# Two-layer cross-attention kernel: start-up order, delayed second output save, and a reworked last batch

A Trainium2 kernel in raw Bass, reviewed for correctness before it was run.

## The reference

~~~python
import numpy as np
import jax
import jax.numpy as jnp
def _softmax(x, axis=-1):
    return jax.nn.softmax(x, axis=axis)
def _gelu(x):
    return jax.nn.gelu(x, approximate=True)
def _silu(x):
    return jax.nn.silu(x)
def _sigmoid(x):
    return jax.nn.sigmoid(x)
def _layernorm(x, axis=-1, eps=1e-05):
    m = jnp.mean(x, axis=axis, keepdims=True)
    v = jnp.var(x, axis=axis, keepdims=True)
    return (x - m) / jnp.sqrt(v + eps)
def _scatter_add(tgt, idx, src, axis=0):
    return tgt.at[idx].add(src)
def _segment_sum(src, seg, n):
    return jax.ops.segment_sum(src, seg, n)
kernel_name = 'mk_xattn_seq_d2_seqx_r4_2575f5'
def setup_inputs(seed: int=0):
    np.random.seed(seed)
    _w = jnp.asarray
    def _rec_inputs():
        import jax
        import jax.numpy as jnp
        _rk = jax.random.key(seed)
        x = -0.000125 + 0.9999 * jax.random.normal(jax.random.fold_in(_rk, 1), (16, 256, 512), jnp.float32)
        _lenS = 256 - jax.random.randint(jax.random.fold_in(_rk, 7), (16,), 0, max(1, 256 // 4) + 1, jnp.int32)
        _lenS2 = 256 - jax.random.randint(jax.random.fold_in(_rk, 8), (16,), 0, max(1, 256 // 4) + 1, jnp.int32)
        _ctx_2048P = jax.random.normal(jax.random.fold_in(_rk, 11), (16, 16, 512), jnp.float32)
        _ctx_2048c = jax.random.dirichlet(jax.random.fold_in(_rk, 511), 0.3 * jnp.ones((16,), jnp.float32), (16, 256))
        _ctx_2048t = jnp.einsum('bsk,bkd->bsd', _ctx_2048c, _ctx_2048P)
        _ctx_2048t = _ctx_2048t * jax.lax.rsqrt(jnp.mean(jnp.square(_ctx_2048t)) + 1e-12) * 0.953939
        ctx_2048 = -1.52775e-05 + 0.999936 * (_ctx_2048t + 0.3 * jax.random.normal(jax.random.fold_in(_rk, 611), (16, 256, 512), jnp.float32))
        return (x, ctx_2048)
    x, ctx_2048 = _rec_inputs()
    def _L0_xattn_setup():
        import jax, jax.numpy as jnp
        import numpy as np
        B, C, CI, N = (16, 256, 128, 512)
        EPS = 1e-05
        def _conv1x1(w, b, x):
            return jnp.einsum('oc,bcn->bon', w, x) + b[None, :, None]
        key = jax.random.key(seed)
        ks = jax.random.split(key, 14)
        s = 0.02
        return {'x': jax.random.normal(ks[0], (B, C, N), jnp.float32), 'x_2': jax.random.normal(ks[1], (B, C, N), jnp.float32), 'theta_w': jax.random.normal(ks[2], (CI, C), jnp.float32) * s, 'theta_b': jax.random.normal(ks[3], (CI,), jnp.float32) * s, 'phi_w': jax.random.normal(ks[4], (CI, C), jnp.float32) * s, 'phi_b': jax.random.normal(ks[5], (CI,), jnp.float32) * s, 'g_w': jax.random.normal(ks[6], (CI, C), jnp.float32) * s, 'g_b': jax.random.normal(ks[7], (CI,), jnp.float32) * s, 'w_w': jax.random.normal(ks[8], (C, CI), jnp.float32) * s, 'w_b': jax.random.normal(ks[9], (C,), jnp.float32) * s, 'bn_gamma': jax.random.normal(ks[10], (C,), jnp.float32), 'bn_beta': jax.random.normal(ks[11], (C,), jnp.float32), 'bn_mean': jax.random.normal(ks[12], (C,), jnp.float32), 'bn_var': jax.random.uniform(ks[13], (C,), jnp.float32, 0.5, 1.5)}
    _L0_xattn_all = _L0_xattn_setup()
    _L0_xattn_in = {k: v for k, v in _L0_xattn_all.items() if k in ('theta_w', 'theta_b', 'phi_w', 'phi_b', 'g_w', 'g_b', 'w_w', 'w_b', 'bn_gamma', 'bn_beta', 'bn_mean', 'bn_var')}
    del _L0_xattn_all
    def _L1_xattn_setup():
        import jax, jax.numpy as jnp
        import numpy as np
        B, C1, C2, N = (8, 256, 256, 512)
        D = C2 // 8
        key = jax.random.key(seed)
        ks = jax.random.split(key, 8)
        s1 = 1.0 / np.sqrt(C1)
        s2 = 1.0 / np.sqrt(C2)
        return {'x1': jax.random.normal(ks[0], (B, C1, N), jnp.float32), 'x2': jax.random.normal(ks[1], (B, C2, N), jnp.float32), 'Wq': jax.random.uniform(ks[2], (D, C1), jnp.float32, -s1, s1), 'bq': jax.random.uniform(ks[3], (D,), jnp.float32, -s1, s1), 'Wk': jax.random.uniform(ks[4], (D, C2), jnp.float32, -s2, s2), 'bk': jax.random.uniform(ks[5], (D,), jnp.float32, -s2, s2), 'Wv': jax.random.uniform(ks[6], (C1, C2), jnp.float32, -s2, s2), 'bv': jax.random.uniform(ks[7], (C1,), jnp.float32, -s2, s2)}
    _L1_xattn_all = _L1_xattn_setup()
    _L1_xattn_in = {k: v for k, v in _L1_xattn_all.items() if k in ('Wq', 'bq', 'Wk', 'bk', 'Wv', 'bv')}
    del _L1_xattn_all
    return {'x': x, 'ctx_2048': ctx_2048, 'L0_xattn_theta_w': _L0_xattn_in['theta_w'], 'L0_xattn_theta_b': _L0_xattn_in['theta_b'], 'L0_xattn_phi_w': _L0_xattn_in['phi_w'], 'L0_xattn_phi_b': _L0_xattn_in['phi_b'], 'L0_xattn_g_w': _L0_xattn_in['g_w'], 'L0_xattn_g_b': _L0_xattn_in['g_b'], 'L0_xattn_w_w': _L0_xattn_in['w_w'], 'L0_xattn_w_b': _L0_xattn_in['w_b'], 'L0_xattn_bn_gamma': _L0_xattn_in['bn_gamma'], 'L0_xattn_bn_beta': _L0_xattn_in['bn_beta'], 'L0_xattn_bn_mean': _L0_xattn_in['bn_mean'], 'L0_xattn_bn_var': _L0_xattn_in['bn_var'], 'L1_xattn_Wq': _L1_xattn_in['Wq'], 'L1_xattn_bq': _L1_xattn_in['bq'], 'L1_xattn_Wk': _L1_xattn_in['Wk'], 'L1_xattn_bk': _L1_xattn_in['bk'], 'L1_xattn_Wv': _L1_xattn_in['Wv'], 'L1_xattn_bv': _L1_xattn_in['bv']}
def reference(x, ctx_2048, L0_xattn_theta_w, L0_xattn_theta_b, L0_xattn_phi_w, L0_xattn_phi_b, L0_xattn_g_w, L0_xattn_g_b, L0_xattn_w_w, L0_xattn_w_b, L0_xattn_bn_gamma, L0_xattn_bn_beta, L0_xattn_bn_mean, L0_xattn_bn_var, L1_xattn_Wq, L1_xattn_bq, L1_xattn_Wk, L1_xattn_bk, L1_xattn_Wv, L1_xattn_bv):
    import jax
    import jax.numpy as jnp
    def _L0_xattn_ref(x, x_2, theta_w, theta_b, phi_w, phi_b, g_w, g_b, w_w, w_b, bn_gamma, bn_beta, bn_mean, bn_var):
        import jax, jax.numpy as jnp
        import numpy as np
        B, C, CI, N = (16, 256, 128, 512)
        EPS = 1e-05
        def _conv1x1(w, b, x):
            return jnp.einsum('oc,bcn->bon', w, x) + b[None, :, None]
        g_x = _conv1x1(g_w, g_b, x_2).transpose(0, 2, 1)
        theta_x = _conv1x1(theta_w, theta_b, x).transpose(0, 2, 1)
        phi_x = _conv1x1(phi_w, phi_b, x_2)
        W = jnp.einsum('bnc,bcm->bnm', theta_x, phi_x) / phi_x.shape[-1]
        y = jnp.einsum('bnm,bmc->bnc', W, g_x).transpose(0, 2, 1)
        wy = _conv1x1(w_w, w_b, y)
        inv_std = jax.lax.rsqrt(bn_var + EPS)
        wy = bn_gamma[None, :, None] * (wy - bn_mean[None, :, None]) * inv_std[None, :, None] + bn_beta[None, :, None]
        return wy + x
    def _L1_xattn_ref(x1, x2, Wq, bq, Wk, bk, Wv, bv):
        import jax, jax.numpy as jnp
        import numpy as np
        B, C1, C2, N = (8, 256, 256, 512)
        D = C2 // 8
        q = jnp.einsum('bcn,dc->bnd', x1, Wq) + bq
        k = jnp.einsum('bcn,dc->bdn', x2, Wk) + bk[:, None]
        v = jnp.einsum('bcn,dc->bdn', x2, Wv) + bv[:, None]
        attn = jax.nn.softmax(jnp.einsum('bnd,bdm->bnm', q, k), axis=2)
        attn_out = jnp.einsum('bcm,bnm->bcn', v, attn)
        return attn_out + x1
    x = _L0_xattn_ref(x, ctx_2048, L0_xattn_theta_w, L0_xattn_theta_b, L0_xattn_phi_w, L0_xattn_phi_b, L0_xattn_g_w, L0_xattn_g_b, L0_xattn_w_w, L0_xattn_w_b, L0_xattn_bn_gamma, L0_xattn_bn_beta, L0_xattn_bn_mean, L0_xattn_bn_var)
    x = _L1_xattn_ref(x, ctx_2048, L1_xattn_Wq, L1_xattn_bq, L1_xattn_Wk, L1_xattn_bk, L1_xattn_Wv, L1_xattn_bv)
    return x
_drawn_inputs = setup_inputs
def setup_inputs(seed=0):
    import zlib
    import numpy as np
    out = dict(_drawn_inputs(seed))
    spreads = {}
    factors = {'L0_xattn_theta_w': 3.266,
     'L0_xattn_theta_b': 8.0,
     'L0_xattn_phi_w': 3.147,
     'L0_xattn_phi_b': 8.0,
     'L0_xattn_g_w': 3.456,
     'L0_xattn_g_b': 8.0,
     'L0_xattn_w_w': 3.179,
     'L0_xattn_w_b': 4.075,
     'L1_xattn_bk': 64.0,
     'L1_xattn_bv': 2.824,
     'L1_xattn_bq': 7.213}
    for name, (base, spread) in spreads.items():
        noise = np.random.default_rng([zlib.crc32(name.encode()), seed]).standard_normal(out[name].shape)
        drawn = base * np.exp(spread * noise) if base else spread * noise
        out[name] = jnp.asarray(drawn.astype(out[name].dtype))
    for name, factor in factors.items():
        out[name] = (out[name] * factor).astype(out[name].dtype)
    return out
~~~

## The kernel before

This version passed the check below.

~~~python
from collections import namedtuple
from contextlib import ExitStack
import concourse.bass as bass
from concourse import mybir
P = 128
F32 = mybir.dt.float32
F32R = mybir.dt.float32r
ALU = mybir.AluOpType
ACT = mybir.ActivationFunctionType
AX_X = mybir.AxisListType.X
EPS = 1e-5
COL_THETA_B, COL_BQ, COL_BK, COL_BV, COL_WB, COL_GAMMA, COL_BETA, COL_MEAN, COL_VAR = 0, 1, 2, 3, 5, 7, 9, 11, 13
COLS = 15
class Batch(namedtuple("Batch", "pair parity")):
    def number(self):
        return self.pair * 2 + self.parity
    def plus(self, n):
        both = self.parity + n
        return Batch(self.pair + both // 2, both % 2)
def count(batch, per_batch, done):
    return batch.number() * per_batch + done
def xattn_kernel(nc, x, ctx, w_pgv, w_pack_a, w_pack_b, CI, D, out):
    B, C, N = x.shape
    A_COLS, B_COLS = w_pack_a.shape[1], w_pack_b.shape[1]
    CK, NT, REP = C // P, N // P, P // D
    PG = 2 * CI
    assert CI == P and N == 512 and PG + C == 512 and REP == NT and B % 2 == 0
    x_rows = x.rearrange("b (k p) n -> b p k n", p=P)
    ctx_rows = ctx.rearrange("b (k p) n -> b p k n", p=P)
    out_rows = out.rearrange("b (k p) n -> b k p n", p=P)
    with ExitStack() as stack:
        def sb(name, shape, dt=F32):
            return stack.enter_context(nc.sbuf_tensor(name, shape, dt))
        def ps(name):
            return stack.enter_context(nc.psum_tensor(name, [P, 512], F32))
        def sem(name):
            return stack.enter_context(nc.semaphore(name))
        s_ps = [ps(f"s_ps{j}") for j in range(NT)]
        pv_ps = [ps(f"pv_ps{c}") for c in range(CK)]
        ring_ps = [ps(f"ring_ps{r}") for r in range(2)]
        k_ps = pv_ps[0]
        q_ps, q_st_ps = s_ps[2], s_ps[3]
        RING = ["pgv0", "pgv1", "pgv2", "pgv3", "theta", "mt", "t1", "wy0", "wy1"]
        def bank(batch, item):
            return ring_ps[(batch.parity * len(RING) + RING.index(item)) % 2]
        pack_a = sb("pack_a", [P, A_COLS])
        pack_b = sb("pack_b", [P, B_COLS])
        def views(pack, widths):
            ends = [sum(widths[:n + 1]) for n in range(len(widths))]
            return [pack[:, end - width:end] for end, width in zip(ends, widths)]
        wk, bpg, ident, vec = views(pack_a, (CK * D, PG, P, COLS))
        wtheta_raw, ww_raw, wq = views(pack_b, (CK * CI, CK * CI, CK * D))
        wk, wq, wtheta_raw, ww_raw = (w.rearrange("p (k n) -> p k n", k=CK) for w in (wk, wq, wtheta_raw, ww_raw))
        pgv_raw = sb("pgv_raw", [P, CK, 512])
        pgv_wh = sb("pgv_wh", [P, CK, 512], F32R)
        pgv_wl = sb("pgv_wl", [P, CK, 512], F32R)
        wtheta_h = sb("wtheta_h", [P, CK, CI], F32R)
        wtheta_l = sb("wtheta_l", [P, CK, CI], F32R)
        ww_scaled = sb("ww_scaled", [P, CK, CI])
        ww = sb("ww", [P, C])
        stack_sel = {(w, part): sb(f"sel_{w}_{part}", [P, NT, REP, D], F32R) for w in "qk" for part in "hl"}
        STACK_GROUPS = {("q", "h"): (0, 1), ("q", "l"): (2, 3), ("k", "h"): (0, 2), ("k", "l"): (1, 3)}
        bn = sb("bn", [P, 8, CK])
        bn_shift = sb("bn_shift", [P, CK])
        x_sb = [sb(f"x_sb{p}", [P, CK, N]) for p in range(2)]
        ctx_sb = [sb(f"ctx_sb{p}", [P, CK, N]) for p in range(2)]
        ctx_h = [sb(f"ctx_h{p}", [P, CK, N], F32R) for p in range(2)]
        ctx_l = [sb(f"ctx_l{p}", [P, CK, N], F32R) for p in range(2)]
        x_h = sb("x_h", [P, CK, N], F32R)
        x_l = sb("x_l", [P, CK, N], F32R)
        phig = sb("phig", [P, NT, PG])
        theta_h = sb("theta_h", [P, N], F32R)
        theta_l = sb("theta_l", [P, N], F32R)
        mt = sb("mt", [P, CI])
        t1_h = sb("t1_h", [P, C], F32R)
        t1_l = sb("t1_l", [P, C], F32R)
        x1 = [sb(f"x1_{p}", [P, CK, N]) for p in range(2)]
        v_h = [sb(f"v_h{p}", [P, NT, C], F32R) for p in range(2)]
        v_l = [sb(f"v_l{p}", [P, NT, C], F32R) for p in range(2)]
        k_h, k_l = sb("k_h", [P, P], F32R), sb("k_l", [P, P], F32R)
        q_h, q_l = sb("q_h", [P, P], F32R), sb("q_l", [P, P], F32R)
        k_st, q_st = sb("k_st", [P, N], F32R), sb("q_st", [P, N], F32R)
        negmax = sb("negmax", [P, NT])
        rowsum = sb("rowsum", [P, NT])
        rowinv = sb("rowinv", [P, NT])
        probs = sb("probs", [P, NT, N])
        pt_h = sb("pt_h", [P, NT, N], F32R)
        pt_l = sb("pt_l", [P, NT, N], F32R)
        out_sb = [sb(f"out_sb{p}", [P, CK, N]) for p in range(2)]
        pack_a_loaded, pack_b_loaded = sem("pack_a_loaded"), sem("pack_b_loaded")
        pgv_loaded = sem("pgv_loaded")
        ctx_loaded = [sem(f"ctx_loaded{p}") for p in range(2)]
        x_loaded = [sem(f"x_loaded{p}") for p in range(2)]
        stored = [sem(f"stored{p}") for p in range(2)]
        bn_steps, std_ready = sem("bn_steps"), sem("std_ready")
        ww_scaled_done, ww_ready, ww_saved = sem("ww_scaled_done"), sem("ww_ready"), sem("ww_saved")
        weights_split, sel_steps = sem("weights_split"), sem("sel_steps")
        SEL_STEPS = 3 * len(stack_sel)
        ctx_h_done, ctx_l_done = sem("ctx_h_done"), sem("ctx_l_done")
        x_h_done, x_l_done = sem("x_h_done"), sem("x_l_done")
        k_ready, pgv_ready, theta_ready, mt_ready = sem("k_ready"), sem("pgv_ready"), sem("theta_ready"), sem("mt_ready")
        t1_ready, wy_ready, q_ready = sem("t1_ready"), sem("wy_ready"), sem("q_ready")
        k_st_ready, q_st_ready = sem("k_st_ready"), sem("q_st_ready")
        s_ready, pt_ready, pv_ready = sem("s_ready"), sem("pt_ready"), sem("pv_ready")
        kh_saved, vh_saved, thetah_saved, mt_saved = sem("kh_saved"), sem("vh_saved"), sem("thetah_saved"), sem("mt_saved")
        t1h_saved, qh_saved, exp_done, probs_done_act = sem("t1h_saved"), sem("qh_saved"), sem("exp_done"), sem("probs_done_act")
        k_st_saved, q_st_saved = sem("k_st_saved"), sem("q_st_saved")
        pth_saved = sem("pth_saved")
        pgv_saved, x1_saved, negmax_done, rowinv_done = sem("pgv_saved"), sem("x1_saved"), sem("negmax_done"), sem("rowinv_done")
        ptl_saved, out_saved, probs_done_dve = sem("ptl_saved"), sem("out_saved"), sem("probs_done_dve")
        kl_saved, ql_saved, thetal_saved, t1l_saved = sem("kl_saved"), sem("ql_saved"), sem("thetal_saved"), sem("t1l_saved")
        block = stack.enter_context(nc.Block())
        def run_slots(eng, slot):
            slot(Batch(-1, 1), True, False)
            slot(Batch(0, 0), True, True)
            slot(Batch(0, 1), True, True)
            with eng.Fori(1, B // 2 - 1) as pair:
                slot(Batch(pair, 0), True, True)
                slot(Batch(pair, 1), True, True)
            slot(Batch(B // 2 - 1, 0), True, True)
            slot(Batch(B // 2 - 1, 1), False, True)
        def is_at_least(batch, n):
            return batch.number() >= n if isinstance(batch.pair, int) else True
        def is_at_most(batch, n):
            return batch.number() <= n if isinstance(batch.pair, int) else n >= B - 3
        @block.sync
        def _(sp):
            sp.dma_start(ctx_sb[0][:], ctx_rows[0]).then_inc(ctx_loaded[0], 16)
            sp.dma_start(pack_a[:], w_pack_a).then_inc(pack_a_loaded, 16)
            sp.dma_start(x_sb[0][:], x_rows[0]).then_inc(x_loaded[0], 16)
            sp.dma_start(ctx_sb[1][:], ctx_rows[1]).then_inc(ctx_loaded[1], 16)
            sp.dma_start(x_sb[1][:], x_rows[1]).then_inc(x_loaded[1], 16)
            def slot(b, layer0, layer1):
                if not layer1:
                    return
                n, p = b.number(), b.parity
                if is_at_most(b, B - 3):
                    sp.wait_ge(ctx_h_done, count(b, 1, 1))
                    sp.wait_ge(ctx_l_done, count(b, 1, 1))
                    sp.wait_ge(k_ready, count(b, 1, 1))
                    sp.dma_start(ctx_sb[p][:], ctx_rows[n + 2]).then_inc(ctx_loaded[p], 16)
                    sp.wait_ge(x1_saved, count(b, CK, CK))
                    sp.dma_start(x_sb[p][:], x_rows[n + 2]).then_inc(x_loaded[p], 16)
                for c in range(CK):
                    sp.wait_ge(out_saved, count(b, CK, c + 1))
                    sp.dma_start(out_rows[n, c], out_sb[p][:, c, :]).then_inc(stored[p], 16)
            run_slots(sp, slot)
            for p in range(2):
                sp.wait_ge(stored[p], 16 * CK * (B // 2))
        @block.gpsimd
        def _(pool):
            def split_low(b):
                pool.wait_ge(ctx_h_done, count(b, 1, 1))
                nc.gpsimd.tensor_tensor(ctx_l[b.parity][:], ctx_sb[b.parity][:], ctx_h[b.parity][:].bitcast(F32),
                                        ALU.subtract).then_inc(ctx_l_done, 1)
            def split_x(a):
                pool.wait_ge(x_h_done, count(a, 1, 1))
                nc.gpsimd.tensor_tensor(x_l[:], x_sb[a.parity][:], x_h[:].bitcast(F32), ALU.subtract).then_inc(x_l_done, 1)
            split_low(Batch(0, 0))
            for sel in stack_sel.values():
                nc.gpsimd.memset(sel[:].bitcast(mybir.dt.uint32), 0).then_inc(sel_steps, 1)
            pool.wait_ge(sel_steps, len(stack_sel))
            pool.wait_ge(pack_a_loaded, 16)
            for key, groups in STACK_GROUPS.items():
                for g in groups:
                    nc.gpsimd.tensor_copy(stack_sel[key][:, :, g, :],
                                          ident.rearrange("p (j d) -> p j d", j=NT)).then_inc(sel_steps, 1)
            split_x(Batch(0, 0))
            def slot(b, layer0, layer1):
                if is_at_most(b, B - 3):
                    split_low(b.plus(2))
                    split_x(b.plus(2))
            run_slots(pool, slot)
        @block.scalar
        def _(act):
            act.dma_start(pgv_raw[:], w_pgv.rearrange("(k p) n -> p k n", p=P)).then_inc(pgv_loaded, 16)
            act.dma_start(pack_b[:], w_pack_b).then_inc(pack_b_loaded, 16)
            act.wait_ge(ctx_loaded[0], 16)
            nc.scalar.copy(ctx_h[0][:], ctx_sb[0][:]).then_inc(ctx_h_done, 1)
            act.wait_ge(pack_a_loaded, 16)
            act.wait_ge(bn_steps, 1)
            nc.scalar.activation(bn[:, 1, :], bn[:, 0, :], ACT.Sqrt).then_inc(std_ready, 1)
            def save_stack(ready, a, src, dst, saved):
                act.wait_ge(ready, count(a, 1, 1))
                nc.scalar.copy(dst[:], src[:]).then_inc(saved, 1)
            def save_k_high(a):
                act.wait_ge(k_ready, count(a, 1, 1))
                nc.scalar.activation(k_h[:], k_ps[:, 0:P], ACT.Identity,
                                     bias=vec[:, COL_BK:COL_BK + 1]).then_inc(kh_saved, 1)
            def save_v_high(a, j):
                act.wait_ge(pgv_ready, count(a, NT, j + 1))
                nc.scalar.copy(v_h[a.parity][:, j, :], bank(a, f"pgv{j}")[:, PG:]).then_inc(vh_saved, 1)
            def exponential(b, j):
                act.wait_ge(negmax_done, count(b, NT, j + 1))
                nc.scalar.activation(probs[:, j, :], s_ps[j][:], ACT.Exp, bias=negmax[:, j:j + 1],
                                     accum_out=rowsum[:, j:j + 1]).then_inc(exp_done, 1)
            def normalise(b, j):
                act.wait_ge(rowinv_done, count(b, 2, 2))
                nc.scalar.activation(probs[:, j, :], probs[:, j, :], ACT.Copy,
                                     scale=rowinv[:, j:j + 1]).then_inc(probs_done_act, 1)
            def slot(b, layer0, layer1):
                a = b.plus(1)
                if layer0:
                    save_k_high(a)
                if layer1:
                    exponential(b, 0)
                    exponential(b, 1)
                if layer0:
                    save_v_high(a, 0)
                if layer1:
                    exponential(b, 2)
                    exponential(b, 3)
                if layer0:
                    save_v_high(a, 1)
                    save_stack(k_st_ready, a, k_ps, k_st, k_st_saved)
                if layer1:
                    normalise(b, 2)
                if layer0:
                    save_v_high(a, 2)
                if layer0:
                    save_v_high(a, 3)
                if layer1:
                    normalise(b, 3)
                if layer0:
                    act.wait_ge(theta_ready, count(a, 1, 1))
                    nc.scalar.activation(theta_h[:], bank(a, "theta")[:], ACT.Identity,
                                         bias=vec[:, COL_THETA_B:COL_THETA_B + 1]).then_inc(thetah_saved, 1)
                if layer1:
                    for i in range(NT):
                        act.wait_ge(pt_ready, count(b, NT, i + 1))
                        nc.scalar.copy(pt_h[:, i, :], s_ps[i][:]).then_inc(pth_saved, 1)
                if layer0:
                    act.wait_ge(mt_ready, count(a, 1, 1))
                    nc.scalar.copy(mt[:], bank(a, "mt")[:, 0:CI]).then_inc(mt_saved, 1)
                    act.wait_ge(t1_ready, count(a, 1, 1))
                    nc.scalar.copy(t1_h[:], bank(a, "t1")[:, 0:C]).then_inc(t1h_saved, 1)
                    act.wait_ge(q_ready, count(a, 1, 1))
                    nc.scalar.activation(q_h[:], q_ps[:, 0:P], ACT.Identity,
                                         bias=vec[:, COL_BQ:COL_BQ + 1]).then_inc(qh_saved, 1)
                    save_stack(q_st_ready, a, q_st_ps, q_st, q_st_saved)
            run_slots(act, slot)
        @block.vector
        def _(dve):
            def split_high(b):
                dve.wait_ge(ctx_loaded[b.parity], (b.pair + 1) * 16)
                nc.vector.tensor_copy(ctx_h[b.parity][:], ctx_sb[b.parity][:]).then_inc(ctx_h_done, 1)
            def split_x_high(a):
                dve.wait_ge(x_loaded[a.parity], (a.pair + 1) * 16)
                if is_at_least(a, 1):
                    dve.wait_ge(theta_ready, count(a.plus(-1), 1, 1))
                nc.vector.tensor_copy(x_h[:], x_sb[a.parity][:]).then_inc(x_h_done, 1)
            dve.wait_ge(pgv_loaded, 16)
            nc.vector.tensor_copy(pgv_wh[:], pgv_raw[:]).then_inc(weights_split, 1)
            dve.wait_ge(weights_split, 1)
            nc.vector.tensor_tensor(pgv_wl[:], pgv_raw[:], pgv_wh[:].bitcast(F32), ALU.subtract).then_inc(weights_split, 1)
            split_x_high(Batch(0, 0))
            dve.wait_ge(pack_b_loaded, 16)
            nc.vector.tensor_copy(wtheta_h[:], wtheta_raw).then_inc(weights_split, 1)
            dve.wait_ge(weights_split, 3)
            nc.vector.tensor_tensor(wtheta_l[:], wtheta_raw, wtheta_h[:].bitcast(F32), ALU.subtract).then_inc(weights_split, 1)
            steps = [0]
            def step(instruction):
                steps[0] += 1
                instruction.then_inc(bn_steps, 1)
                dve.wait_ge(bn_steps, steps[0])
            def col(c):
                return vec[:, c:c + CK]
            var, std, inv, sq, half, scale, diff, prod = (bn[:, k, :] for k in range(8))
            dve.wait_ge(pack_a_loaded, 16)
            dve.wait_ge(pack_b_loaded, 16)
            step(nc.vector.tensor_scalar(var, col(COL_VAR), EPS, None, ALU.add))
            dve.wait_ge(std_ready, 1)
            step(nc.vector.reciprocal(inv, std))
            step(nc.vector.tensor_tensor(sq, inv, inv, ALU.mult))
            step(nc.vector.tensor_tensor(half, sq, var, ALU.mult))
            step(nc.vector.tensor_scalar(half, half, -0.5, 1.5, ALU.mult, ALU.add))
            step(nc.vector.tensor_tensor(inv, inv, half, ALU.mult))
            step(nc.vector.tensor_tensor(scale, inv, col(COL_GAMMA), ALU.mult))
            step(nc.vector.tensor_tensor(diff, col(COL_WB), col(COL_MEAN), ALU.subtract))
            step(nc.vector.tensor_tensor(prod, diff, scale, ALU.mult))
            step(nc.vector.tensor_tensor(bn_shift[:], prod, col(COL_BETA), ALU.add))
            for c in range(CK):
                nc.vector.tensor_scalar(ww_scaled[:, c, :], ww_raw[:, c, :], scale[:, c:c + 1], 1.0 / N,
                                        ALU.mult, ALU.mult).then_inc(ww_scaled_done, 1)
            def save_ww():
                dve.wait_ge(ww_ready, 1)
                nc.vector.tensor_copy(ww[:], s_ps[1][:, 0:C]).then_inc(ww_saved, 1)
            def row_max(b, j):
                dve.wait_ge(s_ready, count(b, NT, j + 1))
                nc.vector.tensor_reduce(negmax[:, j:j + 1], s_ps[j][:], AX_X, ALU.max, negate=True).then_inc(negmax_done, 1)
            def row_inverse(b, h):
                dve.wait_ge(exp_done, count(b, NT, 2 * h + 2))
                nc.vector.reciprocal(rowinv[:, 2 * h:2 * h + 2], rowsum[:, 2 * h:2 * h + 2]).then_inc(rowinv_done, 1)
            def normalise(b, j):
                dve.wait_ge(rowinv_done, count(b, 2, 1))
                nc.vector.tensor_scalar(probs[:, j, :], probs[:, j, :], rowinv[:, j:j + 1], None,
                                        ALU.mult).then_inc(probs_done_dve, 1)
            def save_pgv(a, j):
                src = bank(a, f"pgv{j}")
                dve.wait_ge(vh_saved, count(a, NT, j + 1))
                nc.vector.tensor_tensor(phig[:, j, :], src[:, 0:PG], bpg, ALU.add)
                nc.vector.tensor_tensor(v_l[a.parity][:, j, :], src[:, PG:], v_h[a.parity][:, j, :].bitcast(F32),
                                        ALU.subtract).then_inc(pgv_saved, 1)
            def save_low(high_saved, a, src, bias, high, low, saved):
                dve.wait_ge(high_saved, count(a, 1, 1))
                if bias is None:
                    nc.vector.tensor_tensor(low[:], src, high[:].bitcast(F32), ALU.subtract).then_inc(saved, 1)
                else:
                    nc.vector.scalar_tensor_tensor(low[:], src, vec[:, bias:bias + 1], high[:].bitcast(F32),
                                                   ALU.add, ALU.subtract).then_inc(saved, 1)
            def save_x1(a, c):
                dve.wait_ge(wy_ready, count(a, CK, c + 1))
                if c == 0:
                    dve.wait_ge(x_loaded[a.parity], (a.pair + 1) * 16)
                nc.vector.scalar_tensor_tensor(x1[a.parity][:, c, :], bank(a, f"wy{c}")[:], bn_shift[:, c:c + 1],
                                               x_sb[a.parity][:, c, :], ALU.add, ALU.add).then_inc(x1_saved, 1)
            def save_out(b, c):
                dve.wait_ge(pv_ready, count(b, CK, c + 1))
                if c == 0 and is_at_least(b, 2):
                    dve.wait_ge(stored[b.parity], b.pair * (16 * CK))
                nc.vector.scalar_tensor_tensor(out_sb[b.parity][:, c, :], pv_ps[c][:], vec[:, COL_BV + c:COL_BV + c + 1],
                                               x1[b.parity][:, c, :], ALU.add, ALU.add).then_inc(out_saved, 1)
            def save_pt_low(b, tiles):
                for i in tiles:
                    dve.wait_ge(pth_saved, count(b, NT, i + 1))
                    nc.vector.tensor_tensor(pt_l[:, i, :], s_ps[i][:], pt_h[:, i, :].bitcast(F32),
                                            ALU.subtract).then_inc(ptl_saved, 1)
            def slot(b, layer0, layer1):
                a = b.plus(1)
                if layer1:
                    row_max(b, 0)
                if layer0:
                    save_low(kh_saved, a, k_ps[:, 0:P], COL_BK, k_h, k_l, kl_saved)
                if layer1:
                    for j in range(1, NT):
                        row_max(b, j)
                if layer0:
                    save_pgv(a, 0)
                if layer1:
                    row_inverse(b, 0)
                    row_inverse(b, 1)
                    normalise(b, 0)
                else:
                    save_ww()
                if layer0:
                    save_pgv(a, 1)
                if layer1:
                    normalise(b, 1)
                if layer0:
                    save_pgv(a, 2)
                    save_pgv(a, 3)
                if is_at_most(b, B - 3):
                    split_high(b.plus(2))
                if layer0:
                    save_low(thetah_saved, a, bank(a, "theta")[:], COL_THETA_B, theta_h, theta_l, thetal_saved)
                if layer1:
                    save_pt_low(b, range(NT))
                if layer0:
                    save_low(t1h_saved, a, bank(a, "t1")[:, 0:C], None, t1_h, t1_l, t1l_saved)
                if is_at_most(b, B - 3):
                    split_x_high(b.plus(2))
                if layer0:
                    for c in range(CK):
                        save_x1(a, c)
                if layer1:
                    save_out(b, 0)
                if layer0:
                    save_low(qh_saved, a, q_ps[:, 0:P], COL_BQ, q_h, q_l, ql_saved)
                if layer1:
                    save_out(b, 1)
            run_slots(dve, slot)
        @block.tensor
        def _(pe):
            pe.wait_ge(pack_a_loaded, 16)
            def transpose_ww():
                pe.wait_ge(ww_scaled_done, CK)
                for c in range(CK):
                    last = nc.tensor.transpose(s_ps[1][:, c * P:(c + 1) * P], ww_scaled[:, c, :], ident)
                last.then_inc(ww_ready, 1)
            def project_32(w, src, dst):
                for kk in range(CK):
                    for j in range(NT):
                        last = nc.tensor.matmul(dst[j * D:(j + 1) * D, 0:P], w[:, kk, :], src[:, kk, j * P:(j + 1) * P],
                                                start=(kk == 0), stop=(kk == CK - 1), tile_position=(0, j * D))
                return last
            def stack_parts(which, high, low, dst):
                for j in range(NT):
                    for part, src in (("h", high), ("l", low)):
                        last = nc.tensor.matmul(dst[:, j * P:(j + 1) * P],
                                                stack_sel[which, part][:, j].rearrange("p r d -> p (r d)"), src[:],
                                                start=(part == "h"), stop=(part == "l"))
                return last
            def split_product(dst, pairs):
                terms = [(s[i], m[j]) for i, j in ((0, 0), (0, 1), (1, 0)) for s, m in pairs]
                for n, (stationary, moving) in enumerate(terms):
                    last = nc.tensor.matmul(dst, stationary, moving, start=(n == 0), stop=(n == len(terms) - 1))
                return last
            def project_k(a):
                pe.wait_ge(ctx_loaded[a.parity], (a.pair + 1) * 16)
                if is_at_least(a, 2):
                    pe.wait_ge(out_saved, count(a.plus(-2), CK, 1))
                project_32(wk, ctx_sb[a.parity], k_ps).then_inc(k_ready, 1)
            def stack_k(a):
                pe.wait_ge(kl_saved, count(a, 1, 1))
                if is_at_most(a, 0):
                    pe.wait_ge(sel_steps, SEL_STEPS)
                stack_parts("k", k_h, k_l, k_ps).then_inc(k_st_ready, 1)
            def project_pgv(a, j):
                p = a.parity
                if j == 0:
                    pe.wait_ge(ctx_l_done, count(a, 1, 1))
                if j >= 2:
                    pe.wait_ge(pgv_saved, count(a, NT, j - 1))
                elif is_at_least(a, 1):
                    pe.wait_ge(x1_saved, count(a.plus(-1), CK, j + 1))
                if is_at_most(a, 0):
                    pe.wait_ge(weights_split, 2)
                split_product(bank(a, f"pgv{j}")[:],
                              [((ctx_h[p][:, kk, j * P:(j + 1) * P], ctx_l[p][:, kk, j * P:(j + 1) * P]),
                                (pgv_wh[:, kk, :], pgv_wl[:, kk, :])) for kk in range(CK)]).then_inc(pgv_ready, 1)
            def project_theta(a):
                pe.wait_ge(x_l_done, count(a, 1, 1))
                pe.wait_ge(pgv_saved, count(a, NT, 3))
                if is_at_most(a, 0):
                    pe.wait_ge(weights_split, 4)
                split_product(bank(a, "theta")[:],
                              [((wtheta_h[:, kk, :], wtheta_l[:, kk, :]), (x_h[:, kk, :], x_l[:, kk, :]))
                               for kk in range(CK)]).then_inc(theta_ready, 1)
            def product_mt(a):
                pe.wait_ge(pgv_saved, count(a, NT, NT))
                for j in range(NT):
                    last = nc.tensor.matmul(bank(a, "mt")[:, 0:CI], phig[:, j, CI:PG], phig[:, j, 0:CI],
                                            start=(j == 0), stop=(j == NT - 1))
                last.then_inc(mt_ready, 1)
            def product_t1(a):
                pe.wait_ge(thetal_saved, count(a, 1, 1))
                pe.wait_ge(mt_saved, count(a, 1, 1))
                if is_at_most(a, 0):
                    pe.wait_ge(ww_saved, 1)
                nc.tensor.matmul(bank(a, "t1")[:, 0:C], mt[:], ww[:], start=True, stop=True).then_inc(t1_ready, 1)
            def product_wy(a, c):
                if c == 0:
                    pe.wait_ge(t1l_saved, count(a, 1, 1))
                cols = slice(c * P, (c + 1) * P)
                split_product(bank(a, f"wy{c}")[:],
                              [((t1_h[:, cols], t1_l[:, cols]), (theta_h[:], theta_l[:]))]).then_inc(wy_ready, 1)
            def project_q(a):
                pe.wait_ge(x1_saved, count(a, CK, CK))
                if is_at_most(a, 0):
                    pe.wait_ge(pack_b_loaded, 16)
                if is_at_least(a, 1):
                    pe.wait_ge(ptl_saved, count(a.plus(-1), NT, NT))
                project_32(wq, x1[a.parity], q_ps).then_inc(q_ready, 1)
            def stack_q(a):
                pe.wait_ge(ql_saved, count(a, 1, 1))
                stack_parts("q", q_h, q_l, q_st_ps).then_inc(q_st_ready, 1)
            def scores(b):
                pe.wait_ge(q_st_saved, count(b, 1, 1))
                pe.wait_ge(k_st_saved, count(b, 1, 1))
                for j in range(NT):
                    nc.tensor.matmul(s_ps[j][:], q_st[:, j * P:(j + 1) * P], k_st[:], start=True,
                                     stop=True).then_inc(s_ready, 1)
            def transpose_probs(b):
                pe.wait_ge(probs_done_dve, count(b, 2, 2))
                pe.wait_ge(probs_done_act, count(b, 2, 2))
                for i in range(NT):
                    for j in range(NT):
                        last = nc.tensor.transpose(s_ps[i][:, j * P:(j + 1) * P], probs[:, j, i * P:(i + 1) * P], ident)
                    last.then_inc(pt_ready, 1)
            def attend(b, c, steps):
                p = b.parity
                for step in steps:
                    i, n = divmod(step, 3)
                    if step == 0:
                        if c == 0 and is_at_most(b, B - 2):
                            pe.wait_ge(k_st_saved, count(b.plus(1), 1, 1))
                        if is_at_least(b, 1):
                            pe.wait_ge(out_saved, count(b.plus(-1), CK, c + 1))
                    if c == 0 and n == 0:
                        pe.wait_ge(ptl_saved, count(b, NT, i + 1))
                    v, pt = ((v_h, pt_h), (v_h, pt_l), (v_l, pt_h))[n]
                    last = nc.tensor.matmul(pv_ps[c][:], v[p][:, i, c * P:(c + 1) * P], pt[:, i, :],
                                            start=(step == 0), stop=(step == 3 * NT - 1))
                if 3 * NT - 1 in steps:
                    last.then_inc(pv_ready, 1)
            def slot(b, layer0, layer1):
                a = b.plus(1)
                if layer0:
                    project_k(a)
                if layer1:
                    scores(b)
                if layer0:
                    project_pgv(a, 0)
                    project_pgv(a, 1)
                    if not layer1:
                        transpose_ww()
                    stack_k(a)
                    project_pgv(a, 2)
                    project_pgv(a, 3)
                    project_theta(a)
                if layer1:
                    transpose_probs(b)
                if layer0:
                    product_mt(a)
                if layer1:
                    attend(b, 0, range(0, 3))
                if layer0:
                    product_t1(a)
                if layer1:
                    attend(b, 0, range(3, 3 * NT))
                if layer0:
                    product_wy(a, 0)
                    product_wy(a, 1)
                if layer1:
                    attend(b, 1, range(0, 5))
                if layer0:
                    project_q(a)
                if layer1:
                    attend(b, 1, range(5, 9))
                if layer0:
                    stack_q(a)
                if layer1:
                    attend(b, 1, range(9, 3 * NT))
            run_slots(pe, slot)
def pack_vectors(C, CI, D, theta_b, bq, bk, over_c):
    import numpy as np
    cols = [theta_b.reshape(CI, 1), np.concatenate([bq] * (P // D)).reshape(P, 1),
            np.concatenate([bk] * (P // D)).reshape(P, 1)]
    cols += [v.reshape(C // P, P).T for v in over_c]
    return np.ascontiguousarray(np.concatenate(cols, axis=1))
def kernel(**inputs):
    import numpy as np
    import concourse.bacc as bacc
    from concourse.bass_utils import run_bass_kernel_spmd
    a = {k: np.asarray(v) for k, v in inputs.items()}
    B, C, N = a["x"].shape
    CI, D = a["L0_xattn_theta_w"].shape[0], a["L1_xattn_Wq"].shape[0]
    def rows_of(w):
        return w.reshape(C // P, P, -1).transpose(1, 0, 2).reshape(P, -1)
    vectors = pack_vectors(C, CI, D, a["L0_xattn_theta_b"], a["L1_xattn_bq"], a["L1_xattn_bk"],
                           [a["L1_xattn_bv"], a["L0_xattn_w_b"], a["L0_xattn_bn_gamma"],
                            a["L0_xattn_bn_beta"], a["L0_xattn_bn_mean"], a["L0_xattn_bn_var"]])
    b_pg = np.concatenate([a["L0_xattn_phi_b"], a["L0_xattn_g_b"]])
    arrays = {
        "x_dram": a["x"],
        "ctx_dram": a["ctx_2048"],
        "w_pgv_dram": np.concatenate([a["L0_xattn_phi_w"].T, a["L0_xattn_g_w"].T, a["L1_xattn_Wv"].T], axis=1),
        "w_pack_a_dram": np.concatenate([rows_of(a["L1_xattn_Wk"].T), np.broadcast_to(b_pg, (P, 2 * CI)),
                                         np.eye(P, dtype=np.float32), vectors], axis=1),
        "w_pack_b_dram": np.concatenate([rows_of(a["L0_xattn_theta_w"].T), rows_of(a["L0_xattn_w_w"]),
                                         rows_of(a["L1_xattn_Wq"].T)], axis=1),
    }
    arrays = {k: np.ascontiguousarray(v) for k, v in arrays.items()}
    nc = bacc.Bacc("TRN2", target_bir_lowering=False, num_devices=1)
    args = [nc.dram_tensor(k, v.shape, mybir.dt.from_np(v.dtype), kind="ExternalInput").ap() for k, v in arrays.items()]
    out = nc.dram_tensor("out_dram", (B, C, N), F32, kind="ExternalOutput").ap()
    xattn_kernel(nc, *args, CI, D, out)
    r = run_bass_kernel_spmd(nc, [arrays], core_ids=[0])
    return r.results[0]["out_dram"]
~~~

## The change

The change shortens both ends of the pipeline. At the start, the batch-norm arithmetic and the `ww` transpose move behind the first projections, and the pool engine clears the selectors before its first split. In the steady state, the second half of a batch's output is saved one slot later, so the vector engine does not stall at the slot's end. In the last slot the vector engine normalises all four probability tiles, and the tensor engine transposes each tile as soon as it is ready.

~~~diff
--- before.py
+++ after.py
@@ -155,11 +155,11 @@
                                         ALU.subtract).then_inc(ctx_l_done, 1)
             def split_x(a):
                 pool.wait_ge(x_h_done, count(a, 1, 1))
                 nc.gpsimd.tensor_tensor(x_l[:], x_sb[a.parity][:], x_h[:].bitcast(F32), ALU.subtract).then_inc(x_l_done, 1)
-            split_low(Batch(0, 0))
             for sel in stack_sel.values():
                 nc.gpsimd.memset(sel[:].bitcast(mybir.dt.uint32), 0).then_inc(sel_steps, 1)
+            split_low(Batch(0, 0))
             pool.wait_ge(sel_steps, len(stack_sel))
             pool.wait_ge(pack_a_loaded, 16)
             for key, groups in STACK_GROUPS.items():
                 for g in groups:
@@ -212,15 +212,15 @@
                     exponential(b, 3)
                 if layer0:
                     save_v_high(a, 1)
                     save_stack(k_st_ready, a, k_ps, k_st, k_st_saved)
-                if layer1:
+                if layer1 and layer0:
                     normalise(b, 2)
                 if layer0:
                     save_v_high(a, 2)
                 if layer0:
                     save_v_high(a, 3)
-                if layer1:
+                if layer1 and layer0:
                     normalise(b, 3)
                 if layer0:
                     act.wait_ge(theta_ready, count(a, 1, 1))
                     nc.scalar.activation(theta_h[:], bank(a, "theta")[:], ACT.Identity,
@@ -248,8 +248,18 @@
                 dve.wait_ge(x_loaded[a.parity], (a.pair + 1) * 16)
                 if is_at_least(a, 1):
                     dve.wait_ge(theta_ready, count(a.plus(-1), 1, 1))
                 nc.vector.tensor_copy(x_h[:], x_sb[a.parity][:]).then_inc(x_h_done, 1)
+            steps = [0]
+            var, std, inv, sq, half, scale, diff, prod = (bn[:, k, :] for k in range(8))
+            def step(instruction):
+                steps[0] += 1
+                instruction.then_inc(bn_steps, 1)
+                dve.wait_ge(bn_steps, steps[0])
+            def col(c):
+                return vec[:, c:c + CK]
+            dve.wait_ge(pack_a_loaded, 16)
+            step(nc.vector.tensor_scalar(var, col(COL_VAR), EPS, None, ALU.add))
             dve.wait_ge(pgv_loaded, 16)
             nc.vector.tensor_copy(pgv_wh[:], pgv_raw[:]).then_inc(weights_split, 1)
             dve.wait_ge(weights_split, 1)
             nc.vector.tensor_tensor(pgv_wl[:], pgv_raw[:], pgv_wh[:].bitcast(F32), ALU.subtract).then_inc(weights_split, 1)
@@ -257,32 +267,22 @@
             dve.wait_ge(pack_b_loaded, 16)
             nc.vector.tensor_copy(wtheta_h[:], wtheta_raw).then_inc(weights_split, 1)
             dve.wait_ge(weights_split, 3)
             nc.vector.tensor_tensor(wtheta_l[:], wtheta_raw, wtheta_h[:].bitcast(F32), ALU.subtract).then_inc(weights_split, 1)
-            steps = [0]
-            def step(instruction):
-                steps[0] += 1
-                instruction.then_inc(bn_steps, 1)
-                dve.wait_ge(bn_steps, steps[0])
-            def col(c):
-                return vec[:, c:c + CK]
-            var, std, inv, sq, half, scale, diff, prod = (bn[:, k, :] for k in range(8))
-            dve.wait_ge(pack_a_loaded, 16)
-            dve.wait_ge(pack_b_loaded, 16)
-            step(nc.vector.tensor_scalar(var, col(COL_VAR), EPS, None, ALU.add))
-            dve.wait_ge(std_ready, 1)
-            step(nc.vector.reciprocal(inv, std))
-            step(nc.vector.tensor_tensor(sq, inv, inv, ALU.mult))
-            step(nc.vector.tensor_tensor(half, sq, var, ALU.mult))
-            step(nc.vector.tensor_scalar(half, half, -0.5, 1.5, ALU.mult, ALU.add))
-            step(nc.vector.tensor_tensor(inv, inv, half, ALU.mult))
-            step(nc.vector.tensor_tensor(scale, inv, col(COL_GAMMA), ALU.mult))
-            step(nc.vector.tensor_tensor(diff, col(COL_WB), col(COL_MEAN), ALU.subtract))
-            step(nc.vector.tensor_tensor(prod, diff, scale, ALU.mult))
-            step(nc.vector.tensor_tensor(bn_shift[:], prod, col(COL_BETA), ALU.add))
-            for c in range(CK):
-                nc.vector.tensor_scalar(ww_scaled[:, c, :], ww_raw[:, c, :], scale[:, c:c + 1], 1.0 / N,
-                                        ALU.mult, ALU.mult).then_inc(ww_scaled_done, 1)
+            def batch_norm():
+                dve.wait_ge(std_ready, 1)
+                step(nc.vector.reciprocal(inv, std))
+                step(nc.vector.tensor_tensor(sq, inv, inv, ALU.mult))
+                step(nc.vector.tensor_tensor(half, sq, var, ALU.mult))
+                step(nc.vector.tensor_scalar(half, half, -0.5, 1.5, ALU.mult, ALU.add))
+                step(nc.vector.tensor_tensor(inv, inv, half, ALU.mult))
+                step(nc.vector.tensor_tensor(scale, inv, col(COL_GAMMA), ALU.mult))
+                for c in range(CK):
+                    nc.vector.tensor_scalar(ww_scaled[:, c, :], ww_raw[:, c, :], scale[:, c:c + 1], 1.0 / N,
+                                            ALU.mult, ALU.mult).then_inc(ww_scaled_done, 1)
+                step(nc.vector.tensor_tensor(diff, col(COL_WB), col(COL_MEAN), ALU.subtract))
+                step(nc.vector.tensor_tensor(prod, diff, scale, ALU.mult))
+                step(nc.vector.tensor_tensor(bn_shift[:], prod, col(COL_BETA), ALU.add))
             def save_ww():
                 dve.wait_ge(ww_ready, 1)
                 nc.vector.tensor_copy(ww[:], s_ps[1][:, 0:C]).then_inc(ww_saved, 1)
             def row_max(b, j):
@@ -335,25 +335,35 @@
                     for j in range(1, NT):
                         row_max(b, j)
                 if layer0:
                     save_pgv(a, 0)
+                if layer1 and is_at_least(b, 1):
+                    save_out(b.plus(-1), 1)
                 if layer1:
                     row_inverse(b, 0)
+                    if not layer0:
+                        normalise(b, 0)
+                        normalise(b, 1)
                     row_inverse(b, 1)
-                    normalise(b, 0)
-                else:
-                    save_ww()
+                    if layer0:
+                        normalise(b, 0)
+                    else:
+                        normalise(b, 2)
+                        normalise(b, 3)
                 if layer0:
                     save_pgv(a, 1)
-                if layer1:
-                    normalise(b, 1)
-                if layer0:
+                    if layer1:
+                        normalise(b, 1)
                     save_pgv(a, 2)
                     save_pgv(a, 3)
+                if not layer1:
+                    batch_norm()
                 if is_at_most(b, B - 3):
                     split_high(b.plus(2))
                 if layer0:
                     save_low(thetah_saved, a, bank(a, "theta")[:], COL_THETA_B, theta_h, theta_l, thetal_saved)
+                if not layer1:
+                    save_ww()
                 if layer1:
                     save_pt_low(b, range(NT))
                 if layer0:
                     save_low(t1h_saved, a, bank(a, "t1")[:, 0:C], None, t1_h, t1_l, t1l_saved)
@@ -365,11 +375,10 @@
                 if layer1:
                     save_out(b, 0)
                 if layer0:
                     save_low(qh_saved, a, q_ps[:, 0:P], COL_BQ, q_h, q_l, ql_saved)
-                if layer1:
-                    save_out(b, 1)
             run_slots(dve, slot)
+            save_out(Batch(B // 2 - 1, 1), 1)
         @block.tensor
         def _(pe):
             pe.wait_ge(pack_a_loaded, 16)
             def transpose_ww():
@@ -459,15 +468,25 @@
                 pe.wait_ge(k_st_saved, count(b, 1, 1))
                 for j in range(NT):
                     nc.tensor.matmul(s_ps[j][:], q_st[:, j * P:(j + 1) * P], k_st[:], start=True,
                                      stop=True).then_inc(s_ready, 1)
-            def transpose_probs(b):
-                pe.wait_ge(probs_done_dve, count(b, 2, 2))
-                pe.wait_ge(probs_done_act, count(b, 2, 2))
-                for i in range(NT):
+            def transpose_probs(b, last_batch):
+                def block(i, j):
+                    return nc.tensor.transpose(s_ps[i][:, j * P:(j + 1) * P], probs[:, j, i * P:(i + 1) * P], ident)
+                if last_batch:
                     for j in range(NT):
-                        last = nc.tensor.transpose(s_ps[i][:, j * P:(j + 1) * P], probs[:, j, i * P:(i + 1) * P], ident)
-                    last.then_inc(pt_ready, 1)
+                        pe.wait_ge(probs_done_dve, count(b, 2, j + 1))
+                        for i in range(NT):
+                            done = block(i, j)
+                            if j == NT - 1:
+                                done.then_inc(pt_ready, 1)
+                else:
+                    pe.wait_ge(probs_done_dve, count(b, 2, 2))
+                    pe.wait_ge(probs_done_act, count(b, 2, 2))
+                    for i in range(NT):
+                        for j in range(NT):
+                            done = block(i, j)
+                        done.then_inc(pt_ready, 1)
             def attend(b, c, steps):
                 p = b.parity
                 for step in steps:
                     i, n = divmod(step, 3)
@@ -491,18 +510,18 @@
                     scores(b)
                 if layer0:
                     project_pgv(a, 0)
                     project_pgv(a, 1)
-                    if not layer1:
-                        transpose_ww()
                     stack_k(a)
                     project_pgv(a, 2)
                     project_pgv(a, 3)
                     project_theta(a)
                 if layer1:
-                    transpose_probs(b)
+                    transpose_probs(b, not layer0)
                 if layer0:
                     product_mt(a)
+                if not layer1:
+                    transpose_ww()
                 if layer1:
                     attend(b, 0, range(0, 3))
                 if layer0:
                     product_t1(a)
~~~

## The check

The check is the build for the chip, then a run in the instruction-level simulator with its race detector on. The run must end, and the outputs must be finite and agree with the reference within bounds. The ways it can end:

A. it passes
B. a data race: two accesses to the same memory (SBUF, PSUM or DRAM) that nothing orders, a PSUM bank conflict among them
C. a semaphore race: a wait that different increments can meet, or an increment or clear that is not ordered with a wait and can change what the wait sees
D. deadlock or hang: instructions wait on each other for ever, whether the build finds the cycle, the simulator stops, or the run times out
E. NaN or inf turns up in an output or on the way
F. wrong values: finite, but they differ from the reference by more than the check allows
G. a read of memory that was never written or still holds another tile's data, or an access out of bounds
H. the build refuses the kernel: no space, an operand or instruction that the hardware rules do not allow, or a check of the builder such as low-precision accumulation
I. the chip stops the program with an error

## The review, before the run

**Last slot, PSUM `s_ps` (highest risk).** With `last_batch`, the loop is j-outer. After `pe.wait_ge(probs_done_dve, count(b, 2, j + 1))` it writes `s_ps[i][:, j*P:(j+1)*P]` for all four i. At b=15, j=0 the wait is 31, met by `normalise(15, 0)`.

That instruction follows `row_inverse(15, 0)`, which waits `exp_done >= count(15, 4, 2) = 62`. So only exponentials 0 and 1 are known to have finished. The first column of transposes also writes `s_ps[2]` and `s_ps[3]`, which `exponential(15, 2)` and `exponential(15, 3)` read on the scalar engine.

Those two wait only on `negmax_done`, and nothing makes PE wait for `exp_done >= 64`. The wait for 64 is in `row_inverse(15, 1)`, which stands after `normalise(15, 0)` and `normalise(15, 1)`. PE first gets that ordering at j=2, with count 33.

The old code waited for both DVE tiles and both ACT tiles before any transpose, so it covered all four reads. `save_out(14, 1)` may delay DVE long enough for exp 3 to finish in time, but delay is not ordering. The PSUM page of the Trainium skill treats a TensorE write beside a ScalarE read of one bank and quadrant as a collision.

**Last slot, `rowinv`.** DVE's `normalise` still says `dve.wait_ge(rowinv_done, count(b, 2, 1))`, which is 31. That was enough for j = 0 and 1. Now `normalise(b, 2)` and `normalise(b, 3)` follow `row_inverse(b, 1)`, whose increment makes the value 32.

The wait for 31 is already met, so `normalise(15, 2)` may read `rowinv[:, 2:3]` right behind the reciprocal that writes it. The VectorE page of the Trainium skill reports stale `[P,1]` scalar operands for such a read with no semaphore between. ACT's own `normalise` uses `count(b, 2, 2)`. This is a second unordered pair.

**Counts in the last slot.** `probs_done_dve` enters at 30 and gets four increments. PE waits for 31, 32, 33, 34, so nothing hangs. `pt_ready` still gets four increments in order of i. `probs_done_act` is neither incremented nor awaited there.

**Delayed `save_out(b-1, 1)`.**
- The order of `out_saved` is still (b,0), (b,1), (b+1,0).
- `pv_ps[1]` is next written by `attend(b, 1, …)`, which waits `out_saved >= count(b-1, 2, 2)`. DVE reaches that save early in slot b.
- DVE reads `x1[(b-1).parity]` before `save_x1(b+1)` rewrites it later in the same slot.
- `out_sb` is guarded by the `stored` wait at c=0.
- SP issues the loads for b+2 before it waits for the stores of b. DVE slot b runs `save_out(b-1, 1)` before `split_high(b+2)`, so there is no cycle.
- Slot 15 saves (14,1) and (15,0), and the line after `run_slots` saves (15,1). The total is 32.

**Start-up.**
- `batch_norm` comes after `save_pgv(a, 3)`. PE reaches `transpose_ww` after `product_mt`, which needs `pgv_saved` 4. DVE does not wait on `ww_ready` until `save_ww`, so there is no cycle.
- `product_t1` still waits `ww_saved`, and `s_ps[1]` is otherwise idle in that slot.
- `bn_steps` reaches 1, then stands until `std_ready`, so ACT's wait is unambiguous.
- `ww_raw` is covered by the earlier `pack_b_loaded` wait, and `vec` by `pack_a_loaded`.
- On the pool engine only the order changed. `sel_steps` reaches 4 and later 12.

**Build and numerics.** The local function `block` shadows the outer name only inside `transpose_probs`. Shapes, dtypes and the split products are unchanged. No new uninitialised read appears.

**Least trust.** The j-outer transposes in `transpose_probs`, then the threshold in DVE's `normalise`.

Chances: A 4%, B 89%, C 2%, D 1%, E 0.5%, F 2.5%, G 0.5%, H 0.3%, I 0.2%.

Forecast: B

## The result

The version failed with a data race.

~~~text
RaceCondition: Single-core race (core 0)
READ(rowinv) without proper synchronization with prior op WRITE(rowinv) which is DVE instruction #490, but this READ is only synchronized with DVE instructions through #487.
Prior Instruction I-983 : DVE Reciprocal wait:S[exp_done]>=64 out=[dt.float32@rowinv_set+2:[[4, 128], [1, 2]]] in=[dt.float32@rowsum_set+2:[[4, 128], [1, 2]]]  update:S[rowinv_done]++1
Current Instruction I-985 : DVE TensorScalarPtr wait:S[rowinv_done]>=31 out=[dt.float32@probs_set+1024:[[2048, 128], [1, 512]]] in=[dt.float32@probs_set+1024:[[2048, 128], [1, 512]], dt.float32@rowinv_set+2:[[4, 128], [1, 1]]] op0=AluOpType.mult reverse0=False op1=AluOpType.bypass reverse1=False apply_transpose=False is_tensor_scalar_addr=False is_scalar_tensor_tensor=False is_tensor_tensor_scan=False negate_second_output=False  update:S[probs_done_dve]++1
~~~

## The repair

A later version passed the same check. Against the failing version:

~~~diff
--- before.py
+++ after.py
@@ -43,6 +43,8 @@
         RING = ["pgv0", "pgv1", "pgv2", "pgv3", "theta", "mt", "t1", "wy0", "wy1"]
         def bank(batch, item):
             return ring_ps[(batch.parity * len(RING) + RING.index(item)) % 2]
+        def pt_bank(i, last_batch):
+            return [ring_ps[0], ring_ps[1], s_ps[0], s_ps[1]][i] if last_batch else s_ps[i]
         pack_a = sb("pack_a", [P, A_COLS])
         pack_b = sb("pack_b", [P, B_COLS])
         def views(pack, widths):
@@ -228,7 +230,7 @@
                 if layer1:
                     for i in range(NT):
                         act.wait_ge(pt_ready, count(b, NT, i + 1))
-                        nc.scalar.copy(pt_h[:, i, :], s_ps[i][:]).then_inc(pth_saved, 1)
+                        nc.scalar.copy(pt_h[:, i, :], pt_bank(i, not layer0)[:]).then_inc(pth_saved, 1)
                 if layer0:
                     act.wait_ge(mt_ready, count(a, 1, 1))
                     nc.scalar.copy(mt[:], bank(a, "mt")[:, 0:CI]).then_inc(mt_saved, 1)
@@ -292,7 +294,7 @@
                 dve.wait_ge(exp_done, count(b, NT, 2 * h + 2))
                 nc.vector.reciprocal(rowinv[:, 2 * h:2 * h + 2], rowsum[:, 2 * h:2 * h + 2]).then_inc(rowinv_done, 1)
             def normalise(b, j):
-                dve.wait_ge(rowinv_done, count(b, 2, 1))
+                dve.wait_ge(rowinv_done, count(b, 2, j // 2 + 1))
                 nc.vector.tensor_scalar(probs[:, j, :], probs[:, j, :], rowinv[:, j:j + 1], None,
                                         ALU.mult).then_inc(probs_done_dve, 1)
             def save_pgv(a, j):
@@ -320,10 +322,10 @@
                     dve.wait_ge(stored[b.parity], b.pair * (16 * CK))
                 nc.vector.scalar_tensor_tensor(out_sb[b.parity][:, c, :], pv_ps[c][:], vec[:, COL_BV + c:COL_BV + c + 1],
                                                x1[b.parity][:, c, :], ALU.add, ALU.add).then_inc(out_saved, 1)
-            def save_pt_low(b, tiles):
-                for i in tiles:
+            def save_pt_low(b, last_batch):
+                for i in range(NT):
                     dve.wait_ge(pth_saved, count(b, NT, i + 1))
-                    nc.vector.tensor_tensor(pt_l[:, i, :], s_ps[i][:], pt_h[:, i, :].bitcast(F32),
+                    nc.vector.tensor_tensor(pt_l[:, i, :], pt_bank(i, last_batch)[:], pt_h[:, i, :].bitcast(F32),
                                             ALU.subtract).then_inc(ptl_saved, 1)
             def slot(b, layer0, layer1):
                 a = b.plus(1)
@@ -364,7 +366,7 @@
                 if not layer1:
                     save_ww()
                 if layer1:
-                    save_pt_low(b, range(NT))
+                    save_pt_low(b, not layer0)
                 if layer0:
                     save_low(t1h_saved, a, bank(a, "t1")[:, 0:C], None, t1_h, t1_l, t1l_saved)
                 if is_at_most(b, B - 3):
@@ -471,7 +473,7 @@
                                      stop=True).then_inc(s_ready, 1)
             def transpose_probs(b, last_batch):
                 def block(i, j):
-                    return nc.tensor.transpose(s_ps[i][:, j * P:(j + 1) * P], probs[:, j, i * P:(i + 1) * P], ident)
+                    return nc.tensor.transpose(pt_bank(i, last_batch)[:, j * P:(j + 1) * P], probs[:, j, i * P:(i + 1) * P], ident)
                 if last_batch:
                     for j in range(NT):
                         pe.wait_ge(probs_done_dve, count(b, 2, j + 1))
~~~

## Which parts matter

Each of these was run through the same check:

- only the part of the repair at lines 46 to 46 (from `pack_a = sb("pack_a", [P, A_COLS])`) of the failing version: failed with a data race, as before
- only the part of the repair at lines 295 to 295 (from `dve.wait_ge(rowinv_done, count(b, 2, 1))`) of the failing version: failed with a data race ("PsumBankConflict: PSUM bank conflict (core 0): PE WRITE(s_ps2) and the earlier Activation READ(s_ps2) both use PSUM bank 2, partitions 0-31, and nothing orders them: the earlier instruction is Activation instruction #333 and engine PE is only synchronized with Activation instructions through #332. Two engines may not access one 2048-byte PSUM bank within the same 32-partition quadrant at the same time, reads included and whether or not their bytes overlap (here partitions 0-127 on Activation and 0-127 on PE): the bank is one single-ported RAM per partiti")
- the repair without its part at lines 231 to 231 (from `nc.scalar.copy(pt_h[:, i, :], s_ps[i][:]).then_inc(pth_saved, 1)`) of the failing version: failed with a data race ("PsumBankConflict: PSUM bank conflict (core 0): Activation READ(s_ps0) and the earlier PE WRITE(s_ps0) both use PSUM bank 0, partitions 0-31, and nothing orders them: the earlier instruction is PE instruction #1849 and engine Activation is only synchronized with PE instructions through #1847. Two engines may not access one 2048-byte PSUM bank within the same 32-partition quadrant at the same time, reads included and whether or not their bytes overlap (here partitions 0-127 on PE and 0-127 on Activation): the bank is one single-ported RAM per partition and")
- the repair without its part at lines 295 to 295 (from `dve.wait_ge(rowinv_done, count(b, 2, 1))`) of the failing version: failed with a data race, as before
- the repair without its part at lines 474 to 474 (from `return nc.tensor.transpose(s_ps[i][:, j * P:(j + 1) * P], probs[:, j, `) of the failing version: failed with a data race ("PsumBankConflict: PSUM bank conflict (core 0): PE WRITE(s_ps2) and the earlier Activation READ(s_ps2) both use PSUM bank 2, partitions 0-31, and nothing orders them: the earlier instruction is Activation instruction #333 and engine PE is only synchronized with Activation instructions through #332. Two engines may not access one 2048-byte PSUM bank within the same 32-partition quadrant at the same time, reads included and whether or not their bytes overlap (here partitions 0-127 on Activation and 0-127 on PE): the bank is one single-ported RAM per partiti")

## Why

**The fault the tool reported.** In the last slot (b=15), `layer0` is False, so the DVE program order is now `row_inverse(b, 0)`, `normalise(b, 0)`, `normalise(b, 1)`, `row_inverse(b, 1)`, `normalise(b, 2)`, `normalise(b, 3)`. `normalise` kept its old wait, `dve.wait_ge(rowinv_done, count(b, 2, 1))`. That is 15·2+1 = 31, whichever j is passed.

`rowinv_done` stands at 30 when the slot begins. `row_inverse(15, 0)` raises it to 31 and `row_inverse(15, 1)` to 32. The value 31 vouches only for columns 0 and 1 of `rowinv`.

`normalise(15, 2)` reads column 2, which the second reciprocal writes. The message shows this pair: I-983 is the reciprocal with `wait:S[exp_done]>=64` and output `rowinv_set+2`; I-985 waits `S[rowinv_done]>=31` and reads `rowinv_set+2`. The numbers agree with the code order: #487 fits `row_inverse(15, 0)`, then come two normalises, and #490 is `row_inverse(15, 1)`.

Before the change DVE normalised only j=0 and j=1, so the constant 1 was enough. Tiles 2 and 3 belonged to ACT, whose own `normalise` waits `count(b, 2, 2)`.

**A second, independent fault lay behind it.** `transpose_probs` in the last batch is j-outer. After `probs_done_dve` reaches 31 it writes one block into each of the four `s_ps` banks. That count follows `exp_done >= 62`, so only exponentials 0 and 1 are known to be finished. Exponentials 2 and 3 may still be reading `s_ps[2]` and `s_ps[3]`.

With only the threshold repaired, the run failed on this: PE WRITE(s_ps2) against Activation READ(s_ps2), Activation instruction #333, with PE synchronised only through #332. In the last slot the four exponentials are consecutive on ACT, so #332 and #333 fit exponentials 1 and 2.

**What the repair does.** `count(b, 2, j // 2 + 1)` makes the wait 31 for j=0 and 1, and 32 for j=2 and 3. This is a real ordering with the reciprocal that writes the column. The repair without this line failed as before.

`pt_bank` sends the last batch's transposes to `ring_ps[0]`, `ring_ps[1]`, `s_ps[0]`, `s_ps[1]`. The ring banks have no other user in that slot; their last readers, `save_x1(15, c)`, are ordered by the `x1_saved` wait in `project_q(15)`. `s_ps[0]` and `s_ps[1]` are covered by `exp_done >= 62`. So this is a cure too: these transposes no longer touch `s_ps[2]` and `s_ps[3]`. The repair without the change in `block` failed with the s_ps2 conflict again.

The readers must follow the new mapping. Without the ACT change, ACT read s_ps0 after `pt_ready` for i=0, and nothing ordered that read with the last block of i=2, which is written there. The message fits: PE #1849 is two after #1847, as i=2 is two after i=0 in the last j. The `save_pt_low` edits and its call do the same for DVE; leaving them out was not run. The definition of `pt_bank` alone cured nothing.

The start-up reordering and the delayed `save_out` are unchanged by the repair and passed with it.

**Not settled.** The runs do not show why the detector reached the `rowinv` pair before the bank conflict. An alternative cure for the bank, making PE wait for `exp_done` 64 before the first last-batch transpose, was not run; it would hold every transpose of that batch until exponential 3 has finished.

## On a chip

Probably yes. The Trainium skill's VectorE page reports a `[P,1]` scalar operand read stale when the preceding DVE instruction wrote it with no semaphore between, so tile 2 of the last batch would likely be scaled by an old `rowinv`; that measurement used `tensor_reduce` as writer, not a reciprocal. The hidden second fault would raise a PSUM collision, and could corrupt the read, if the transposes really overlapped the exponentials, which the runs do not show.

## The review in hindsight

The forecast was right, and the review named both faults. The deciding step for the reported one was working out the unchanged threshold: "The wait for 31 is already met, so `normalise(15, 2)` may read `rowinv[:, 2:3]` right behind the reciprocal that writes it." That is the instruction pair in the message.

The review ranked the pair second, behind the j-outer transposes, and put the least trust in the latter. The tool reported the `rowinv` pair first. The ranking did not affect the letter, and the run with only line 295 repaired confirmed the bank conflict, including the step "only exponentials 0 and 1 are known to have finished".

The passes it gave to the delayed `save_out`, the start-up order and the last-slot counts held: those lines are unchanged in the version that passed.

## What to carry to other kernels

When a helper is called with new indices, recompute every constant inside its waits: a threshold that covered tiles 0 and 1 says nothing about tiles 2 and 3. Off the tensor engine, program order on one engine does not stand in for that wait. When a loop nest is turned inside out to start sooner, list every bank its first trip now writes and find the wait that covers each earlier access to that bank by another engine. If the destination banks are then moved, move every reader with them, and make the same check for the new banks.
